# A change to a kernel

A Trainium2 kernel in Tile for eight cores. Each change is traced through the code before it is run; then its result is given, and at the end why.

## The inputs

From the reference program:

~~~python
kernel_name = 'mk_seq_preln_d2_jaxref_r8_3d6d4e'
~~~

The reference program's inputs, by name, type and shape, before any split over the cores:

~~~text
L0_attn_x: bfloat16 [1, 2048, 128]
L0_attn_w_qkv: bfloat16 [384, 128]
L0_attn_w_proj: bfloat16 [128, 128]
L0_attn_q_norm_w: bfloat16 [8]
L0_attn_k_norm_w: bfloat16 [8]
L0_ffn_w_freq_real: bfloat16 [128, 128]
L0_ffn_w_freq_imag: bfloat16 [128, 128]
L0_ffn_bias: bfloat16 [128]
L1_attn_Wq: bfloat16 [128, 128]
L1_attn_bq: bfloat16 [128]
L1_attn_Wk: bfloat16 [128, 128]
L1_attn_bk: bfloat16 [128]
L1_attn_Wv: bfloat16 [128, 128]
L1_attn_bv: bfloat16 [128]
L1_attn_Wo: bfloat16 [128, 128]
L1_attn_bo: bfloat16 [128]
L1_attn_stdp: bfloat16 [16]
L1_ffn_Wq: bfloat16 [128, 2560]
L1_ffn_Wkv: bfloat16 [128, 5120]
L1_ffn_Ws: bfloat16 [128, 40]
L1_ffn_Wd: bfloat16 [128, 40]
L1_ffn_Wo: bfloat16 [64, 640]
~~~

## The kernel

This version passes the check below. Parts that the changes do not touch are left out, as marked.

~~~python
import numpy as np
import ml_dtypes
import concourse.bass as bass
from concourse import mybir
from concourse.ap import AP
F32 = mybir.dt.float32
BF = mybir.dt.bfloat16
F16 = mybir.dt.float16
FR = mybir.dt.float32r
ALU = mybir.AluOpType
ACTF = mybir.ActivationFunctionType
AX = mybir.AxisListType
GROUPS = [list(range(8))]
NEG = -30000.0
# ... lines 15 to 22 left out
def bc(ap, shape):
    return ap.to_broadcast(list(shape))
def fast_path(tc, nc, ins, out):
    V, S, G, T, SP = nc.vector, nc.scalar, nc.gpsimd, nc.tensor, nc.sync
    PE_ONLY = {mybir.EngineType.PE}
    S.preload_act_table_set("natural_log_exp_and_others")
# ... lines 29 to 35 stand in the diff
    c_, s_ = np.cos(ang), np.sin(ang)
    cs_np = np.concatenate([c_, c_, s_, s_], 1).astype(np.float32).reshape(16, 128, 16).transpose(1, 0, 2).copy()
    n = np.arange(128)
    th = 2 * np.pi * ((n[:, None] * n[None]) % 128) / 128
    blk = np.kron(np.eye(16), np.ones((8, 8)))
    c0_np = np.cos(th)
    c0_np[0, :] = 0.0
    dft_np = np.concatenate([np.cos(th), np.sin(th), blk, ident_np, c0_np, ident_np - 1.0 / 128], 1).astype(np.float32)
    perm_np = np.zeros((48, 112), np.float32)
# ... lines 45 to 47 left out
            perm_np[g * 8 + d, 32 + g * 8 + d] = 1.0
            perm_np[g * 8 + (d + 4) % 8, 64 + g * 8 + d] = -1.0 if d < 4 else 1.0
    for d in range(16):
        perm_np[32 + d, 96 + d] = 1.0
    perm_np[0:16, 32:96] *= 8.0 ** -0.5
    cst_d = nc.inline_tensor(cst_np, "k_cst")
# ... lines 54 to 63 stand in the diff
        xs = cp.tile([128, 16, 128], BF, name="xs")
        xv = x[0].rearrange("(t p) d -> p t d", p=128)
        SP.dma_start(out=xs[:, 0:4, :], in_=xv[:, 0:4, :])
        pid = SP.partition_id()
        w3 = cp.tile([48, 128], BF, name="w3")
# ... lines 69 to 75 stand in the diff
        qn_, kn_ = ins["L0_attn_q_norm_w"], ins["L0_attn_k_norm_w"]
        S.dma_start(out=cst[:], in_=cst_d[:])
        S.dma_start(out=perm[:], in_=perm_d[:])
        for s in range(3):
            SP.dma_start(out=w3[16 * s:16 * s + 16, :], in_=wq3[s, bass.ds(pid * 16, 16), :])
        SP.dma_start(out=wcol[0:16, :], in_=AP(qn_.tensor, 0, [[0, 2], [1, 8], [1, 1]]))
        SP.dma_start(out=wcol[16:32, :], in_=AP(kn_.tensor, 0, [[0, 2], [1, 8], [1, 1]]))
        S.dma_start(out=xs[:, 4:8, :], in_=xv[:, 4:8, :])
        SP.dma_start(out=cs_sb[:], in_=cs_d[:])
        SP.dma_start(out=qkw[:, 0, :], in_=qn_.partition_broadcast(128))
        SP.dma_start(out=qkw[:, 1, :], in_=kn_.partition_broadcast(128))
        SP.dma_start(out=fold[:], in_=fold_d[:])
        for c in range(2, 4):
            S.dma_start(out=xs[:, 4 * c:4 * c + 4, :], in_=xv[:, 4 * c:4 * c + 4, :])
        dft = cp.tile([128, 768], F32, name="dft")
        SP.dma_start(out=dft[:], in_=dft_d[:])
        sq = {}
        for nm in ["L0_ffn_w_freq_real", "L0_ffn_w_freq_imag", "L0_attn_w_proj", "L1_attn_Wo"]:
            sq[nm] = cp.tile([128, 128], BF, name=nm)
            SP.dma_start(out=sq[nm][:], in_=ins[nm][:, :])
        kvqw = cp.tile([128, 3, 128], BF, name="kvqw")
        for i, nm in enumerate(["L1_attn_Wk", "L1_attn_Wv", "L1_attn_Wq"]):
            SP.dma_start(out=kvqw[:, i, :], in_=ins[nm][:, :])
        bia = cp.tile([128, 5, 128], BF, name="bia")
        for i, nm in enumerate(["L0_ffn_bias", "L1_attn_bk", "L1_attn_bv", "L1_attn_bq", "L1_attn_bo"]):
# ... lines 101 to 103 left out
        SP.dma_start(out=stdb[:], in_=AP(std.tensor, 0, [[1, 16], [0, 8], [1, 1]]))
        xo = cp.tile([128, 2, 128], BF, name="xo")
        SP.dma_start(out=xo[:], in_=x[0][bass.ds(pid * 256, 256), :].rearrange("(a p) d -> p a d", a=2))
        wcf = cp.tile([128, 960], BF, name="wcf")
        SP.dma_start(out=wcf[:, 0:320], in_=ins["L1_ffn_Wkv"][:, bass.ds(pid * 320, 320)])
        SP.dma_start(out=wcf[:, 320:640], in_=ins["L1_ffn_Wq"][:, :])
        SP.dma_start(out=wcf[:, 640:960], in_=ins["L1_ffn_Wkv"][:, bass.ds(pid * 320 + 2560, 320)])
        wgb = cp.tile([128, 80], BF, name="wgb")
        SP.dma_start(out=wgb[:, 0:40], in_=ins["L1_ffn_Wd"][:, :])
        SP.dma_start(out=wgb[:, 40:80], in_=ins["L1_ffn_Ws"][:, :])
        wos = cp.tile([128, 3, 128], BF, name="wos")
        G.memset(wos[:], 0.0)
        wo5 = ins["L1_ffn_Wo"].rearrange("d (e m) -> d e m", e=5)
# ... lines 117 to 142 stand in the diff
        G.memset(epsc[:, 0:1], 1e-5)
        G.memset(epsc[:, 1:2], 1e-6)
        G.memset(epsc[:, 2:3], 1.0)
        wpT = cp.tile([128, 128], F32, name="wpT")
        woT = cp.tile([128, 128], F32, name="woT")
        kvqT = cp.tile([128, 384], F32, name="kvqT")
        Mf = cp.tile([128, 128], F32, name="Mf")
        wg = cp.tile([128, 80], F32, name="wg")
        wgc = cp.tile([128, 80], F32, name="wgc")
        Os = cp.tile([128, 8, 16, 2], F32, name="Os")
        recs = cp.tile([128, 48], F32, name="recs")
        with tc.psum_pool(name="psA", bufs=1) as ps, tc.manual_schedule(engines=PE_ONLY):
# ... lines 155 to 161 stand in the diff
            V.reduce_sum(wm[:], w3[:], axis=AX.X)
            V.tensor_scalar(wm[:], wm[:], 1.0 / 128, None, ALU.mult)
            wc = cp.tile([48, 128], F32, name="wc")
            V.tensor_scalar(wc[:], w3[:], wm[:], None, ALU.subtract)
            wcw = cp.tile([48, 128], F32, name="wcw")
            V.tensor_scalar(wcw[0:32, :], wc[0:32, :], wcol[0:32, :], None, ALU.mult)
            def weights_T():
                pw = misc()
# ... lines 170 to 174 left out
            wcT = cp.tile([128, 2, 112], F16, name="wcT")
# ... lines 176 to 178 left out
            def prep_x(c):
                pt = xtile(BF)
                for i in range(4):
                    T.transpose(pt[:, i * 128:(i + 1) * 128], xs[:, 4 * c + i, :], ident)
                S.copy(xT[:, c * 512:(c + 1) * 512], pt[:, 0:512])
# ... lines 184 to 190 left out
            def prep_z(c):
                cv = ve[:, 4 * c:4 * c + 4]
                z = misc()
                zv = z[:, 0:448].rearrange("p (t f) -> p t f", t=4)
                for i in range(4):
                    tok = xT[:, (4 * c + i) * 128:(4 * c + i + 1) * 128]
                    for k in range(2):
                        T.matmul(zv[:, i, :], tok, wcT[:, k, :], start=(k == 0), stop=(k == 1))
                sqv = wk.tile([128, 4, 32], F32, name="sqv")
                S.activation(sqv[:], zv[:, :, 0:32], ACTF.Square)
                ss = wk.tile([128, 4, 4], F32, name="ss")
                V.tensor_reduce(ss[:], sqv[:].rearrange("p t (g d) -> p t g d", d=8), AX.X, ALU.add)
                ee = wk.tile([128, 4], F32, name="ee")
                G.tensor_scalar(ee[:], cv, 1e-6, None, ALU.mult)
                uu = wk.tile([128, 5, 4], F32, name="uu")
                V.scalar_tensor_tensor(uu[:, 0:4, :], ss[:], 0.125, bc(ee[:].unsqueeze(2), [128, 4, 4]), ALU.mult, ALU.add)
                G.tensor_copy(uu[:, 4, :], cv)
                S.activation(uu[:], uu[:], ACTF.Ln)
                rr = wk.tile([128, 5, 4], F32, name="rr")
                S.activation(rr[:], uu[:], ACTF.Exp, scale=-0.5)
                m1 = wk.tile([128, 4, 4, 8], F32, name="m1")
                m2 = wk.tile([128, 4, 4, 8], F32, name="m2")
                csl = cs_sb[:, 4 * c:4 * c + 4, :].unsqueeze(2)
                V.tensor_tensor(m1[:], zv[:, :, 32:64].rearrange("p t (g d) -> p t g d", d=8),
                                bc(csl[:, :, :, 0:8], [128, 4, 4, 8]), ALU.mult)
                V.tensor_tensor(m2[:], zv[:, :, 64:96].rearrange("p t (g d) -> p t g d", d=8),
                                bc(csl[:, :, :, 8:16], [128, 4, 4, 8]), ALU.mult)
                V.tensor_tensor(m1[:], m1[:], m2[:], ALU.add)
                qn = wk.tile([128, 4, 4, 8], F32, name="qn")
                V.tensor_tensor(qn[:], m1[:], bc(rr[:, 0:4, :].unsqueeze(3), [128, 4, 4, 8]), ALU.mult)
                sg4 = stg[:, 4 * c:4 * c + 4]
                V.tensor_copy(sg4[:, :, :, 0:8], qn[:])
                V.tensor_tensor(sg4[:, :, :, 24:32], qn[:], sg4[:, :, :, 0:8], ALU.subtract)
                G.tensor_copy(sg4[:, :, 0:2, 16:24], sg4[:, :, 0:2, 0:8])
                G.tensor_copy(sg4[:, :, 2:4, 8:16], sg4[:, :, 2:4, 0:8])
                G.tensor_copy(sg4[:, :, 0:2, 8:16], sg4[:, :, 0:2, 24:32])
                G.tensor_copy(sg4[:, :, 2:4, 16:24], sg4[:, :, 2:4, 24:32])
                vf = wk.tile([128, 4, 2, 8], F32, name="vf")
                V.tensor_tensor(vf[:], zv[:, :, 96:112].rearrange("p t (h d) -> p t h d", h=2),
                                bc(rr[:, 4, :].unsqueeze(2).unsqueeze(3), [128, 4, 2, 8]), ALU.mult)
                G.tensor_copy(va4[:, 4 * c:4 * c + 4, :, 0:8], vf[:])
                G.tensor_tensor(va4[:, 4 * c:4 * c + 4, :, 9:17], vf[:], va4[:, 4 * c:4 * c + 4, :, 0:8], ALU.subtract)
# ... lines 233 to 250 stand in the diff
                    T.matmul(pw_[:, 0:384], ident, cst[:, 0:384], start=True, stop=True)
            prep_z(0)
            prep_x(2)
# ... lines 254 to 266 stand in the diff
            kvqf = cp.tile([128, 3, 128], F32, name="kvqf")
            kvqm = cp.tile([128, 3], F32, name="kvqm")
            Cc, Sc, C0 = dft[:, 0:128], dft[:, 128:256], dft[:, 512:640]
            def side0():
                G.tensor_copy(wr[:, 0, :], sq["L0_ffn_w_freq_real"][:])
                G.tensor_copy(wr[:, 1, :], sq["L0_ffn_w_freq_imag"][:])
                G.tensor_scalar(wr[:, 2, :], wr[:, 0, :], -1.0, None, ALU.mult)
                G.tensor_copy(wg[:], wgb[:])
                G.tensor_copy(sg1[:], stdb[:])
# ... lines 276 to 398 stand in the diff
            def atile(dtype=F32):
                return ps.tile([128, 512 if dtype == F32 else 1024], dtype, name="A", tag="A", bufs=6)
            def warm(src, n):
# ... lines 402 to 412 stand in the diff
                rs = wk.tile([128, 2], F32, name="lrs", bufs=4)
                for a in range(2):
                    V.bn_stats(st[:, a, :], src[:, a, :])
                    V.bn_aggr(mv[:, a, :], st[:, a, :])
                S.activation(rs[:], mv[:, :, 1], ACTF.Ln, bias=epsc[:, 0:1])
                S.activation(rs[:], rs[:], ACTF.Exp, scale=-0.5)
                return mv, rs
            def rowsT(src, nm, dst=None):
                pt = atile()
                for a in range(2):
                    T.transpose(pt[:, a * 128:(a + 1) * 128], src[:, a, :], identf)
                xT_ = cp.tile([128, 256], F32, name=nm)
                S.copy(xT_[:], pt[:, 0:256])
                return xT_
            pa = atile()
            pav = pa[:, 0:256].rearrange("p (a d) -> p a d", a=2)
            ptO = atile()
            orf = OR0[:].rearrange("p r f -> p (r f)")
            for a in range(2):
                T.transpose(ptO[:, a * 128:(a + 1) * 128], orf[:, a::2], identf)
            oT = cp.tile([128, 256], F32, name="oT")
            S.copy(oT[:], ptO[:, 0:256])
            for a in range(2):
                T.matmul(pav[:, a, :], oT[:, a * 128:(a + 1) * 128], wpT[:], start=True, stop=True)
# ... lines 437 to 439 left out
            warm(x1[:, 0, :], 3)
            _, r1 = stats(x1)
            x1b = cp.tile([128, 2, 128], F32, name="x1b")
            G.tensor_tensor(x1b[:], x1[:], bc(bia[:, 0:1, :], [128, 2, 128]), ALU.add)
            pa = atile()
            x2 = cp.tile([128, 2, 128], F32, name="x2")
            for a in range(2):
                T.matmul(pa[:, a * 128:(a + 1) * 128], x1T[:, a * 128:(a + 1) * 128], Mf[:], start=True, stop=True)
            for a in range(2):
                V.scalar_tensor_tensor(x2[:, a, :], pa[:, a * 128:(a + 1) * 128], r1[:, a:a + 1], x1b[:, a, :], ALU.mult, ALU.add)
            warm(x1T[:, 0:128], 3)
            x2T = rowsT(x2, "x2T")
            warm(x2[:, 0, :], 3)
            _, r2 = stats(x2)
            x2b = cp.tile([128, 2, 128], F32, name="x2b")
            G.tensor_tensor(x2b[:], x2[:], bc(bia[:, 4:5, :], [128, 2, 128]), ALU.add)
            pkv = atile()
            for a in range(2):
                T.matmul(pkv[:, a * 256:(a + 1) * 256], x2T[:, a * 128:(a + 1) * 128], kvqT[:, 0:256], start=True, stop=True)
            pq = atile()
            for a in range(2):
                T.matmul(pq[:, a * 128:(a + 1) * 128], x2T[:, a * 128:(a + 1) * 128], kvqT[:, 256:384], start=True, stop=True)
# ... lines 462 to 467 left out
            S.activation(ke[:], kvu[:, :, 0:128], ACTF.Exp)
# ... lines 469 to 472 left out
            pkk = atile()
# ... lines 474 to 478 left out
            S.copy(kvs[:, 8:9], pkk[:, 128:129])
            V.tensor_reduce(kvs[:, 0:8], kvm[:].rearrange("p (h v) -> p v h", v=8), AX.X, ALU.add)
# ... lines 481 to 488 left out
            S.activation(qe[:], qu[:], ACTF.Exp)
# ... lines 490 to 494 left out
            warm(q2r[:, 0, :], 6)
            kva = cp.tile([128, 9], F32, name="kva")
            V.tensor_reduce(kva[:], kvr[:].rearrange("p r f -> p f r"), AX.X, ALU.add)
            kvb = cp.tile([128, 2, 128], F32, name="kvb")
            V.tensor_scalar(kvb[:, 1, :], blkm, kva[:, 8:9], None, ALU.mult)
            V.tensor_tensor(kvb[:, 0, :].rearrange("p (h v) -> p h v", v=8), blkm.rearrange("p (h v) -> p h v", v=8),
                            bc(kva[:, 0:8].unsqueeze(1), [128, 16, 8]), ALU.mult)
            pd = atile()
            T.matmul(pd[:, 0:256], kvb[:, 1, :], q2[:], start=True, stop=True)
            pn = atile()
            T.matmul(pn[:, 0:256], kvb[:, 0, :], q2[:], start=True, stop=True)
            dd = cp.tile([128, 256], F32, name="dd")
            S.activation(dd[:], pd[:, 0:256], ACTF.Ln, bias=epsc[:, 1:2])
            S.activation(dd[:], dd[:], ACTF.Exp, scale=-1.0)
            aT = cp.tile([128, 256], F32, name="aT")
            V.tensor_tensor(aT[:], pn[:, 0:256], dd[:], ALU.mult)
            pa = atile()
            for a in range(2):
                T.matmul(pa[:, a * 128:(a + 1) * 128], aT[:, a * 128:(a + 1) * 128], woT[:], start=True, stop=True)
# ... lines 514 to 516 left out
            warm(x3[:, 0, :], 2)
# ... lines 518 to 521 left out
            pt = atile(BF)
            for a in range(2):
                T.transpose(pt[:, a * 128:(a + 1) * 128], xh[:, a, :], ident)
            h3b = cp.tile([128, 256], BF, name="h3b")
            V.tensor_copy(h3b[:], pt[:, 0:256])
# ... lines 527 to 531 left out
            pl = atile()
# ... lines 533 to 536 left out
            for a in range(2):
                T.matmul(pl[:, a * 80:(a + 1) * 80], x3T[:, a * 128:(a + 1) * 128], wgc[:], start=True, stop=True)
            for a in range(2):
                S.activation(sgf[:, a * 80:(a + 1) * 80], pl[:, a * 80:(a + 1) * 80], ACTF.Exp, scale=nr3[:, a:a + 1])
            S.activation(sgf, sgf, ACTF.Ln, bias=epsc[:, 2:3])
            S.activation(sgf, sgf, ACTF.Exp, scale=-1.0)
# ... lines 543 to 567 left out
        with tc.psum_pool(name="psD", bufs=1) as ps:
            def misc(dtype=F32):
                return ps.tile([128, 512 if dtype == F32 else 1024], dtype, name="Z", tag="Z", bufs=1)
            def prep1(n, tt):
                G5 = wk.tile([128, 15, 64], BF, name="G5", bufs=3)
                for half, ns in ((0, 8), (1, 7)):
                    p = ps.tile([128, 512], F32, name="PJ", tag="PJ", bufs=2)
                    T.matmul(p[:, 0:ns * 64], XTf[:, tt * 128:(tt + 1) * 128], wcf[:, half * 512:half * 512 + ns * 64], start=True, stop=True)
                    V.tensor_tensor(G5[:, 8 * half:8 * half + ns, :], p[:, 0:ns * 64].rearrange("p (s d) -> p s d", d=64),
                                    bc(gt[:, tt, 8 * half:8 * half + ns].unsqueeze(2), [128, ns, 64]), ALU.mult)
                g3 = G5[:].rearrange("p (g e) d -> p g e d", g=3)
                t1 = wk.tile([128, 3, 2, 64], BF, name="t1", bufs=3)
                V.tensor_tensor(t1[:], g3[:, :, 0:2, :], g3[:, :, 2:4, :], ALU.add)
                t2 = wk.tile([128, 3, 64], BF, name="t2", bufs=3)
                G.tensor_tensor(t2[:], t1[:, :, 0, :], t1[:, :, 1, :], ALU.add)
                G.tensor_tensor(W3[:, tt, 0:192].rearrange("p (g d) -> p g d", g=3), t2[:], g3[:, :, 4, :], ALU.add)
            def prep2(n, tt):
                o = misc(BF)
                T.transpose(o[:, 0:128], W3[:, tt, 0:128], ident)
                S.copy(KQ[0:64, tt, 0, :], o[0:64, 0:128])
                S.copy(KQ[0:64, tt, 1, :], o[64:128, 0:128])
            accs = {}
            cnt = {}
            def e1(qc, j, st):
                hf, qq = qc // 2, qc % 2
                p = ps.tile([128, 512], F32, name="X", tag="X", bufs=3)
                tq = 8 * qq + hf
                T.matmul(p[:].rearrange("p (a f) -> p a f", a=4), KQ[:, j, 0, :], KQ[:, tq:tq + 7:2, 1, :], start=True, stop=True)
                st["P"] = wk.tile([128, 512], BF, name="PD", bufs=5)
                S.activation(st["P"][:], p[:], ACTF.Exp, scale=0.125)
# ... lines 598 to 602 left out
            def e2(qc, j, st):
                hf, qq = qc // 2, qc % 2
                if qc not in accs:
                    accs[qc] = ps.tile([128, 4, 65], F32, name="acc", tag="acc", bufs=2)
                    T.matmul(accs[qc][:].rearrange("p a d -> p (a d)"), zer[:, 0:128], zer[:, 0:260], start=True, stop=True)
                    cnt[qc] = 0
                for a in range(4):
                    T.matmul(accs[qc][:, a, :], st["P"][:, a * 128:(a + 1) * 128], W3[:, j, 128:193],
                             start=False, stop=True, skip_group_check=True)
                cnt[qc] += 1
                if cnt[qc] == 16:
                    rec = recs[:, 32 + 4 * qc:36 + 4 * qc].unsqueeze(2)
                    V.reciprocal(rec, accs[qc][:, :, 64:65])
                    V.tensor_tensor(oS[hf][:, 4 * qq:4 * qq + 4, 0:64], accs[qc][:, :, 0:64], bc(rec, [128, 4, 64]), ALU.mult)
                    if qq == 1:
                        return lambda: owner(hf)
            def owner(hf):
                if hf == 1:
                    V.tensor_scalar(ok[:, 0, :], recs[:], LO_SUM, None, ALU.is_ge)
                    V.scalar_tensor_tensor(ok[:, 1, :], recs[:], HI_SUM, ok[:, 0, :], ALU.is_le, ALU.mult)
                    V.tensor_reduce(okm[:], ok[:, 1, :], AX.X, ALU.min)
                    V.tensor_copy(oS[1][:, :, 64:66], bc(okm[:].unsqueeze(2), [128, 8, 2]))
# ... lines 625 to 630 left out
                for h in range(8):
                    eng = G if h in (6, 7) else V
                    eng.tensor_tensor(om[:, h, 0:5, :], bc(OR[:, h:h + 1, 0:64], [128, 5, 64]), bc(md[:, hf, h, :].unsqueeze(2), [128, 5, 64]), ALU.mult)
                def fin1():
                    pt = misc()
                    for b in range(3):
                        for k, h in enumerate((0, 1, 2, 6, 3, 4, 7, 5)):
                            T.matmul(pt[:, b * 128:(b + 1) * 128], om[:, h, 2 * b:2 * b + 2, :].rearrange("p e d -> p (e d)"), ident, start=(k == 0), stop=(k == 7))
                    omT = cp.tile([128, 3, 128], BF, name=f"omT{hf}")
                    V.tensor_copy(omT[:].rearrange("p b t -> p (b t)"), pt[:, 0:384])
                    def fin2():
                        py = misc()
# ... lines 643 to 647 left out
                        with tc.collective(replica_groups=GROUPS, shared_outs=[XF[:]], sems=1) as cc:
                            nn = cc.remote_dma_broadcast_einops(XF[:], xf[:], remote_sem=cc.sems[0], repeat="R p f -> S p R f")
                            cc.wait_inc(cc.sems[0], nn, acquire=[XF[:]])
                        SP.dma_start(out=xfin[:, :, hf, :], in_=XF[:])
                        if hf == 1:
                            okr = cp.tile([128, 2], BF, name="okr")
                            V.tensor_reduce(okr[:, 0:1], OR[:, :, 64], AX.X, ALU.min)
                            pb = misc()
                            T.matmul(pb[0:1, 0:1], okr[:, 0:1], cst[:, 384:385], start=True, stop=True)
                            V.tensor_scalar(bad[:], pb[0:1, 0:1], 127.5, None, ALU.is_lt)
                    return fin2
                return fin1
            tiles = [2 * r for r in range(8)] + [2 * r + 1 for r in range(8)]
            done = []
            queue = []
            pend = []
            later = []
            clock = [0.0]
            def emit_e():
                qc, j = queue.pop(0)
# ... lines 668 to 670 left out
                pend.append((qc, j, st))
                drain(2)
                while later and later[0][0] <= clock[0]:
                    f = later.pop(0)[1]()
                    if f is not None:
                        later.append((clock[0] + 4.0, f))
            def drain(keep):
                while len(pend) > keep:
                    f = e2(*pend.pop(0))
                    if f is not None:
                        later.append((clock[0] + 1.0, f))
            prep1(0, tiles[0])
            prep1(1, tiles[1])
            for n, tt in enumerate(tiles):
# ... lines 685 to 687 left out
                done.append(tt)
# ... lines 689 to 696 left out
                for _ in range(2 if n < 8 else 3):
# ... lines 698 to 703 left out
            while later:
                f = later.pop(0)[1]()
                if f is not None:
                    later.append((0, f))
        flag = nc.values_load(bad[0:1, 0:1], min_val=0, max_val=1)
    return flag
def true_max_path(tc, nc, ins, out):
    V, S, G, T, SP = nc.vector, nc.scalar, nc.gpsimd, nc.tensor, nc.sync
    x = ins["L0_attn_x"]
    ident_np = np.eye(128, dtype=ml_dtypes.bfloat16)
    maskT_np = np.where(np.arange(128)[:, None] > np.arange(128)[None, :], NEG, 0.0)
    mask_np = maskT_np.T
    cst_np = np.concatenate([ident_np.astype(np.float32), maskT_np, mask_np], 1).astype(ml_dtypes.bfloat16)
    t = np.arange(2048, dtype=np.float32)
    fr = (32.0 ** (-np.arange(0, 8, 2, dtype=np.float32) / 8)).astype(np.float32)
    ang = (t[:, None] * fr[None]).astype(np.float32)
    cs = np.concatenate([np.cos(ang), np.sin(ang)], 1).astype(np.float32)
    cs_np = cs.reshape(16, 128, 8).transpose(1, 0, 2).copy()
    n = np.arange(128)
    th = 2 * np.pi * ((n[:, None] * n[None]) % 128) / 128
    blk = np.kron(np.eye(16), np.ones((8, 8)))
    dft_np = np.concatenate([np.cos(th), np.sin(th), blk], 1).astype(np.float32)
    cst_d = nc.inline_tensor(cst_np, "sk_cst")
    cs_d = nc.inline_tensor(cs_np, "sk_cs")
    dft_d = nc.inline_tensor(dft_np, "sk_dft")
    pid = SP.partition_id()
    with tc.sbuf_pool(name="cp", bufs=1) as cp, tc.sbuf_pool(name="wk", bufs=2) as wk, \
            tc.psum_pool(name="ps", bufs=2) as ps:
        def ptile(dtype=F32):
            return ps.tile([128, 1536 if dtype == F32 else 3072], dtype, name="S", tag="S", bufs=2)
        def atile(dtype=F32):
            return ps.tile([128, 512 if dtype == F32 else 1024], dtype, name="A", tag="A", bufs=2)
# ... lines 736 to 738 left out
        cst = cp.tile([128, 384], BF, name="cst")
        SP.dma_start(out=xs[:, 0:4, :], in_=xv[:, 0:4, :])
        S.dma_start(out=cst[:], in_=cst_d[:])
# ... lines 742 to 745 left out
        S.dma_start(out=cs_sb[:], in_=cs_d[:])
        qkw = cp.tile([128, 2, 8], BF, name="qkw")
        S.dma_start(out=qkw[:, 0, :], in_=ins["L0_attn_q_norm_w"].partition_broadcast(128))
        S.dma_start(out=qkw[:, 1, :], in_=ins["L0_attn_k_norm_w"].partition_broadcast(128))
        for c in range(1, 4):
            SP.dma_start(out=xs[:, 4 * c:4 * c + 4, :], in_=xv[:, 4 * c:4 * c + 4, :])
        dft = cp.tile([128, 384], F32, name="dft")
        SP.dma_start(out=dft[:], in_=dft_d[:])
        sq = {}
        for nm in ["L0_attn_w_proj", "L0_ffn_w_freq_real", "L0_ffn_w_freq_imag", "L1_attn_Wq", "L1_attn_Wk", "L1_attn_Wv", "L1_attn_Wo"]:
            sq[nm] = cp.tile([128, 128], BF, name=nm)
            SP.dma_start(out=sq[nm][:], in_=ins[nm][:, :])
        bia = cp.tile([128, 4, 128], BF, name="bia")
        for i, nm in enumerate(["L0_ffn_bias", "L1_attn_bk", "L1_attn_bv", "L1_attn_bo"]):
            SP.dma_start(out=bia[:, i, :], in_=ins[nm].partition_broadcast(128))
        bqs = cp.tile([128, 2], BF, name="bqs")
        SP.dma_start(out=bqs[:, 0:1], in_=ins["L1_attn_bq"].unsqueeze(1))
        std = ins["L1_attn_stdp"]
        SP.dma_start(out=bqs[:, 1:2], in_=AP(std.tensor, 0, [[1, 16], [0, 8], [1, 1]]))
        xo = cp.tile([128, 2, 128], BF, name="xo")
        SP.dma_start(out=xo[:], in_=x[0][bass.ds(pid * 256, 256), :].rearrange("(p a) d -> p a d", a=2))
        wcat = cp.tile([128, 3, 320], BF, name="wcat")
        SP.dma_start(out=wcat[:, 0, :], in_=ins["L1_ffn_Wq"][:, :])
        SP.dma_start(out=wcat[:, 1, :], in_=ins["L1_ffn_Wkv"][:, bass.ds(pid * 320, 320)])
        SP.dma_start(out=wcat[:, 2, :], in_=ins["L1_ffn_Wkv"][:, bass.ds(pid * 320 + 2560, 320)])
        wgb = cp.tile([128, 80], BF, name="wgb")
        SP.dma_start(out=wgb[:, 0:40], in_=ins["L1_ffn_Wd"][:, :])
        SP.dma_start(out=wgb[:, 40:80], in_=ins["L1_ffn_Ws"][:, :])
        wg = cp.tile([128, 80], F32, name="wg")
        G.tensor_copy(wg[:], wgb[:])
# ... lines 776 to 778 left out
        SP.dma_start(out=wos[0:64, :, :], in_=wo5[:, 0:5:2, :])
        SP.dma_start(out=wos[64:128, 0:2, :], in_=wo5[:, 1:4:2, :])
        ident = cst[:, 0:128]
        ident16 = cp.tile([128, 128], F16, name="ident16")[:]
        G.tensor_copy(ident16, ident)
        identf = cp.tile([128, 128], F32, name="identf")[:]
        G.tensor_copy(identf, ident)
        maskT = cst[:, 128:256]
        maskq = cst[:, 256:384]
        ones = cp.tile([128, 128], BF, name="ones")
        G.memset(ones[:], 1.0)
        QT = cp.tile([128, 2048], F16, name="QT")
        KT = [cp.tile([128, 2048], F16, name=f"KT{h}") for h in range(2)]
        stg = cp.tile([128, 16, 128], F16, name="stg")
        va = cp.tile([128, 16, 2, 20], BF, name="va")
        for tl in (QT, KT[0], KT[1]):
            G.memset(tl[:], 0.0)
        G.memset(stg[:], 0.0)
        G.memset(va[:], 1.0)
        def evac_transpose(dst, src, w=128):
            dt = src.dtype
            pt = atile(dt)
            T.transpose(pt[0:dst.shape[0], 0:w], src, (ident16 if dt == F16 else ident)[0:src.shape[0], 0:src.shape[0]])
            V.tensor_copy(dst, pt[0:dst.shape[0], 0:w])
        wm = cp.tile([48, 1], F32, name="wm")
        V.reduce_sum(wm[:], w3[:], axis=AX.X)
# ... lines 805 to 807 left out
        wch = cp.tile([48, 2, 128], F16, name="wch")
        V.tensor_copy(wch[:, 0, :], wc[:])
        V.tensor_tensor(wch[:, 1, :], wc[:], wch[:, 0, :], ALU.subtract)
        wcT = cp.tile([128, 2, 48], F16, name="wcT")
# ... lines 812 to 820 left out
        for qk in range(2):
            for h in range(2):
                g = qk * 2 + h
                for s in range(2):
                    sl = slice(4 * s, 4 * s + 4)
                    so = slice(4 - 4 * s, 8 - 4 * s)
                    G.tensor_tensor(TA[:, :, g, sl], cs_sb[:, :, 0:4], bc(wsc[:, qk:qk + 1, sl], [128, 16, 4]), ALU.mult)
# ... lines 828 to 832 left out
        for c in range(4):
            pt = atile(BF)
# ... lines 835 to 886 left out
            pt2 = atile(F16)
# ... lines 888 to 903 left out
        sg1 = cp.tile([128, 1], F32, name="sg1")
# ... lines 905 to 909 left out
        V.tensor_scalar(wT["L1_attn_Wo"][:], pto[:, 0:128], sg1[:], None, ALU.mult)
        wr = cp.tile([128, 3, 128], F32, name="wr")
# ... lines 912 to 914 left out
        Cc, Sc = dft[:, 0:128], dft[:, 128:256]
        uv = cp.tile([128, 2, 128], F32, name="uv")
        pu = atile()
# ... lines 918 to 923 left out
        pm = atile()
        T.matmul(pm[:, 0:128], uv[:, 0, :], Cc, start=True, stop=False)
        T.matmul(pm[:, 0:128], uv[:, 1, :], Sc, start=False, stop=True)
        Mf = cp.tile([128, 128], F32, name="Mf")
# ... lines 928 to 942 left out
        for c in range(4):
            for h in range(2):
                for qt in range(4 * c, 4 * c + 4):
# ... lines 946 to 948 left out
                    for k0 in range(0, nk, 1536):
                        k1 = min(nk, k0 + 1536)
                        def emit(p, k0=k0, k1=k1, qsl=qsl, h=h, nk=nk):
                            for kk in range(k0, k1, 512):
                                ke = min(kk + 512, k1)
                                last = ke == nk
# ... lines 955 to 959 left out
            banks = []
# ... lines 961 to 967 left out
            acc = atile()
            av = acc[:, 0:256].rearrange("p (h t d) -> p h t d", h=2, t=4)
            first = True
            for g0 in range(0, len(banks), 3):
                grp = banks[g0:g0 + 3]
# ... lines 973 to 981 left out
                P = wk.tile([128, 1536], F16, name="P", bufs=3)
                W = 512 * len(grp)
                S.activation(P[:, 0:W], p[:, 0:W], ACTF.Exp)
                for b, bank in enumerate(grp):
                    for (h, j, off, qt0, w) in bank:
                        for a in range(w // 128):
                            po = b * 512 + off + a * 128
# ... lines 989 to 998 left out
            pt = atile()
# ... lines 1000 to 1006 left out
        def layernorm_T(src, nm):
# ... lines 1008 to 1012 left out
            rs = wk.tile([128, 2], F32, name="lrs")
# ... lines 1014 to 1019 left out
            pt = atile()
# ... lines 1021 to 1163 left out
        for c in range(4):
# ... lines 1165 to 1173 left out
            acc = atile()
            av = acc[:, 0:264].rearrange("p (t d) -> p t d", t=4)
            first = True
            for g0 in range(0, 16, 3):
# ... lines 1178 to 1183 left out
                P = wk.tile([128, 1536], BF, name="P", bufs=3)
                W = 512 * len(js)
                S.activation(P[:, 0:W], p[:, 0:W], ACTF.Exp, scale=0.125)
                for b, j in enumerate(js):
                    for a in range(4):
                        po = b * 512 + a * 128
# ... lines 1190 to 1198 left out
            for a in range(4):
                pt = atile(BF)
# ... lines 1201 to 1212 left out
        py = atile()
# ... lines 1214 to 1221 left out
        SP.dma_start(out=out[0].rearrange("(r p a) d -> p r (a d)", r=8, a=2), in_=XF[:])
# ... lines 1223 to 1228 left out
~~~

## The check

Each version is built for the chip and then run in the instruction-level simulator with its race detector on. The run must end, and the outputs must be finite and agree with the reference within bounds. A version can fail by a data race, a semaphore race, a deadlock, NaN or inf, wrong values, a read of memory that it has not written, or a refusal by the build. The simulator fills memory that was never written with NaN and refuses most reads of bytes that still belong to an earlier tile. Tile gives a tile its slot at its first write; tiles of one tag take their slots in the order in which the code first writes them, while other ready work may be reordered; a deadlock over slots is found when the kernel is built.

## Change 1, to the kernel above

~~~diff
--- before.py
+++ after.py
@@ -29,7 +29,8 @@
     x = ins["L0_attn_x"]
     ident_np = np.eye(128, dtype=np.float32)
     maskT_np = np.where(np.arange(128)[:, None] > np.arange(128)[None, :], NEG, 0.0)
-    cst_np = np.concatenate([ident_np, maskT_np, maskT_np.T, np.ones((128, 2))], 1).astype(ml_dtypes.bfloat16)
+    keep_np = np.where(np.arange(128)[:, None] > np.arange(128)[None, :], 0.0, 1.0)
+    cst_np = np.concatenate([ident_np, keep_np, maskT_np.T, np.ones((128, 2))], 1).astype(ml_dtypes.bfloat16)
     t = np.arange(2048, dtype=np.float32)
     fr = (32.0 ** (-np.arange(0, 8, 2, dtype=np.float32) / 8)).astype(np.float32)
     ang = (t[:, None] * fr[None]).astype(np.float32)
@@ -54,10 +55,10 @@
     cs_d = nc.inline_tensor(cs_np, "k_cs")
     dft_d = nc.inline_tensor(dft_np, "k_dft")
     perm_d = nc.inline_tensor(perm_np, "k_perm")
-    one_d = nc.inline_tensor(np.ones((1, 2048), np.float16), "k_one")
-    fold_np = np.zeros((17, 9), np.float32)
-    fold_np[0:9, 0:9] = np.eye(9)
-    fold_np[9:17, 0:8] += np.eye(8)
+    fold_np = np.zeros((128, 18), np.float32)
+    for m_ in range(4):
+        for i_ in range(17):
+            fold_np[32 * m_ + i_, 9 * (m_ // 2) + i_ % 9] = 1.0
     fold_d = nc.inline_tensor(fold_np, "k_fold")
     zero_d = nc.inline_tensor(np.zeros((64, 4096), ml_dtypes.bfloat16), "k_zero")
     with tc.sbuf_pool(name="cp", bufs=1) as cp, tc.sbuf_pool(name="wk", bufs=2) as wk:
@@ -69,7 +70,7 @@
         cst = cp.tile([128, 386], BF, name="cst")
         perm = cp.tile([48, 112], F32, name="perm")
         cs_sb = cp.tile([128, 16, 16], F32, name="cs_sb")
-        fold = cp.tile([17, 9], F32, name="fold")
+        fold = cp.tile([128, 18], F32, name="fold")
         qkw = cp.tile([128, 2, 8], BF, name="qkw")
         wcol = cp.tile([48, 1], BF, name="wcol")
         wq3 = ins["L0_attn_w_qkv"].rearrange("(s r) d -> s r d", s=3)
@@ -117,26 +118,27 @@
         SP.dma_start(out=wos[0:64, :, :], in_=wo5[:, 0:5:2, :])
         SP.dma_start(out=wos[64:128, 0:2, :], in_=wo5[:, 1:4:2, :])
         ident = cst[:, 0:128]
-        maskT = cst[:, 128:256]
+        keep = cst[:, 128:256]
         maskq = cst[:, 256:384]
         blkm = dft[:, 256:384]
         identf = dft[:, 384:512]
         QT = cp.tile([128, 2048], F16, name="QT")
-        KT = [cp.tile([128, 2048], F16, name=f"KT{h}") for h in range(2)]
-        stg = cp.tile([128, 16, 4, 32], F16, name="stg")
-        va = cp.tile([128, 40 * 17], FR, name="va")
-        va4 = va[:, 0:544].rearrange("p (t h f) -> p t h f", t=16, h=2)
-        onef = cp.tile([128, 40 * 17], F32, name="onef")
+        KT = cp.tile([128, 2048], F16, name="KT")
+        stg = cp.tile([128, 16, 4, 64], F16, name="stg")
+        va = cp.tile([128, 784], FR, name="va")
+        va4 = va[:, 96:640].rearrange("p (t h f) -> p t h f", t=16, h=2)
+        onef = cp.tile([128, 784], F32, name="onef")
         mc = cp.tile([128, 128], F16, name="mc")
-        for tl in (QT, KT[0], KT[1]):
-            V.memset(tl[:], 0.0)
-        for h in range(2):
-            SP.dma_start(out=KT[h][64 + h:65 + h, :], in_=one_d[:])
+        oh2 = [cp.tile([128, 512], F32, name=f"oh{i}") for i in range(2)]
+        V.memset(stg[:], 0.0)
+        V.memset(stg[:, :, 2:4, 32:33], 1.0)
         KQ = cp.tile([128, 16, 2, 128], BF, name="KQ")
         SP.dma_start(out=KQ[64:128].rearrange("p t a f -> p (t a f)"), in_=zero_d[:])
         G.memset(onef[:], 1.0)
         G.tensor_copy(va[:], onef[:])
         G.memset(mc[:], 0.0)
+        for i in range(2):
+            G.memset(oh2[i][:], 0.0)
         ident16 = cp.tile([128, 128], F16, name="ident16")[:]
         V.tensor_copy(ident16, ident)
         epsc = cp.tile([128, 3], F32, name="epsc")
@@ -155,7 +157,7 @@
             def xtile(dtype=F32):
                 return ps.tile([128, 1024 if dtype == F32 else 2048], dtype, name="X", tag="X", bufs=2)
             def misc(dtype=F32):
-                return ps.tile([128, 512 if dtype == F32 else 1024], dtype, name="Z", tag="Z", bufs=2)
+                return ps.tile([128, 512 if dtype == F32 else 1024], dtype, name="Z", tag="A", bufs=4)
             zer = cp.tile([128, 272], BF, name="zer")
             G.memset(zer[:], 0.0)
             wm = cp.tile([48, 1], F32, name="wm")
@@ -233,18 +235,21 @@
             def prep_t(c):
                 pt2 = xtile(F16)
                 for i in range(4):
-                    T.transpose(pt2[:, i * 128:(i + 1) * 128], stg[:, 4 * c + i].rearrange("p g f -> p (g f)"), ident16)
+                    T.transpose(pt2[:, i * 128:(i + 1) * 128], stg[:, 4 * c + i, 0:2].rearrange("p g f -> p (g f)"), ident16)
+                    T.transpose(pt2[:, 1024 + i * 128:1152 + i * 128], stg[:, 4 * c + i, 2:4].rearrange("p g f -> p (g f)"), ident16)
                 cc = slice(c * 512, (c + 1) * 512)
-                V.tensor_copy(QT[0:64, cc], pt2[0:64, 0:512])
-                S.copy(KT[0][0:32, cc], pt2[64:96, 0:512])
-                S.copy(KT[1][32:64, cc], pt2[96:128, 0:512])
+                V.tensor_copy(QT[:, cc], pt2[:, 0:512])
+                if c == 0:
+                    S.copy(KT[:, cc], pt2[:, 1024:1536])
+                else:
+                    V.tensor_copy(KT[:, cc], pt2[:, 1024:1536])
             prep_x(0)
             prep_x(1)
             weights_T()
             qkm = cp.tile([128, 4], F32, name="qkm")
             V.tensor_reduce(qkm[:, 0:2], qkw[:], AX.X, ALU.max, apply_absolute_value=True)
             V.tensor_scalar(qkm[:, 2:3], qkm[:, 0:1], qkm[:, 1:2], -0.6 * 8.0 ** 0.5, ALU.mult, ALU.mult)
-            V.tensor_scalar(QT[64:96, 128:2048], QT[64:96, 128:2048], qkm[64:96, 2:3], None, ALU.add)
+            V.tensor_copy(stg[:, 1:16, 0:2, 32], bc(qkm[:, 2:3].unsqueeze(1), [128, 15, 2]))
             def warm(n):
                 pw_ = xtile()
                 for _ in range(n):
@@ -254,13 +259,6 @@
             prep_z(1)
             prep_x(3)
             warm(6)
-            def tr_w(dst, src, scale=None):
-                pt = misc(BF if src.dtype == BF else F32)
-                T.transpose(pt[:, 0:128], src, ident if src.dtype == BF else identf)
-                if scale is None:
-                    S.copy(dst, pt[:, 0:128])
-                else:
-                    S.activation(dst, pt[:, 0:128], ACTF.Copy, scale=scale)
             sg1 = cp.tile([128, 1], F32, name="sg1")
             wr = cp.tile([128, 3, 128], F32, name="wr")
             uv = cp.tile([128, 2, 128], F32, name="uv")
@@ -276,123 +274,104 @@
                 S.activation(sg1[:], sg1[:], ACTF.Exp, scale=-1.0)
                 G.tensor_scalar(sg1[:], sg1[:], 1.0, None, ALU.add)
                 V.reciprocal(sg1[:], sg1[:])
-                for i in range(3):
-                    S.activation(kvqf[:, i, :], kvqw[:, i, :], ACTF.Copy, accum_out=kvqm[:, i:i + 1])
+                V.tensor_reduce(kvqm[:], kvqw[:], AX.X, ALU.add)
                 G.tensor_scalar(kvqm[:], kvqm[:], 1.0 / 128, None, ALU.mult)
                 G.tensor_tensor(kvqf[:], kvqw[:], bc(kvqm[:].unsqueeze(2), [128, 3, 128]), ALU.subtract)
-                tr_w(wpT[:], sq["L0_attn_w_proj"][:])
-            def side1():
-                pu = misc()
-                T.matmul(pu[:, 0:128], wr[:, 0, :], C0, start=True, stop=False)
-                T.matmul(pu[:, 0:128], wr[:, 1, :], Sc, start=False, stop=True)
-                T.matmul(pu[:, 128:256], wr[:, 1, :], C0, start=True, stop=False)
-                T.matmul(pu[:, 128:256], wr[:, 2, :], Sc, start=False, stop=True)
-                S.copy(uv[:, 0, :], pu[:, 0:128])
-                S.activation(uv[:, 1, :], pu[:, 128:256], ACTF.Copy, scale=-1.0)
-            def side2():
-                pm = misc()
-                T.matmul(pm[:, 0:128], uv[:, 0, :], Cc, start=True, stop=False)
-                T.matmul(pm[:, 0:128], uv[:, 1, :], Sc, start=False, stop=True)
-                S.activation(Mf[:], pm[:, 0:128], ACTF.Copy, scale=1.0 / 128)
-            def side3():
-                pg = misc()
-                T.matmul(pg[:, 0:80], dft[:, 640:768], wg[:], start=True, stop=True)
-                S.copy(wgc[:], pg[:, 0:80])
-            sides = [side0, side1, side2, side3,
-                     lambda: tr_w(kvqT[:, 0:128], kvqf[:, 0, :]),
-                     lambda: tr_w(kvqT[:, 128:256], kvqf[:, 1, :]),
-                     lambda: tr_w(kvqT[:, 256:384], kvqf[:, 2, :]),
-                     lambda: tr_w(woT[:], sq["L1_attn_Wo"][:], sg1[:])]
             def first_rows():
                 pm0 = xtile()
                 for h in range(2):
-                    T.matmul(pm0[:, h * 512:h * 512 + 128], QT[:, 0:128], KT[h][:, 0:128], start=True, stop=True)
+                    T.matmul(pm0[:, h * 512:h * 512 + 128], QT[64 * h:64 * h + 64, 0:128], KT[64 * h:64 * h + 64, 0:128], start=True, stop=True)
+                for h in range(2):
                     T.matmul(pm0[:, h * 512:h * 512 + 128], ident, maskq, start=False, stop=True, skip_group_check=True)
-                V.tensor_reduce(mc[:, 64:66], pm0[:].rearrange("p (h k) -> p h k", h=2)[:, :, 0:128], AX.X, ALU.max, negate=True)
+                V.tensor_reduce(mc[:, 32:97:64], pm0[:].rearrange("p (h k) -> p h k", h=2)[:, :, 0:128], AX.X, ALU.max, negate=True)
                 pt0 = misc(F16)
                 T.transpose(pt0[:, 0:128], mc[:], ident16)
-                V.tensor_copy(QT[64:66, 0:128], pt0[64:66, 0:128])
-            accs_ = {}
-            def score(c, h, grp):
+                V.tensor_copy(QT[32:33, 0:128], pt0[32:33, 0:128])
+                V.tensor_copy(QT[96:97, 0:128], pt0[96:97, 0:128])
+            accs_ = []
+            def score(c, grp):
                 p = xtile()
                 W = 0
-                for b, bank in enumerate(grp):
-                    for (j, off, q0, w) in bank:
-                        o = p[:, b * 512 + off:b * 512 + off + w]
-                        T.matmul(o, KT[h][:, j * 128:(j + 1) * 128], QT[:, c * 512 + q0:c * 512 + q0 + w], start=True, stop=True)
-                        if j >= 4 * c:
-                            T.matmul(o[:, 0:128], ident, maskT, start=False, stop=True, skip_group_check=True)
-                        W = max(W, b * 512 + off + w)
-                P = wk.tile([128, 1024], FR, name="P", bufs=4)
-                S.activation(P[:, 0:W], p[:, 0:W], ACTF.Exp)
+                for (j, off, q0, w) in grp:
+                    for h in range(2):
+                        hs = slice(64 * h, 64 * h + 64)
+                        T.matmul(p[:, h * 512 + off:h * 512 + off + w], KT[hs, j * 128:(j + 1) * 128],
+                                 QT[hs, c * 512 + q0:c * 512 + q0 + w], start=True, stop=True)
+                    W = max(W, off + w)
+                P = wk.tile([128, 2, 512], FR, name="P", bufs=6)
+                S.activation(P[:, :, 0:W], p[:].rearrange("p (h f) -> p h f", h=2)[:, :, 0:W], ACTF.Exp)
+                for (j, off, q0, w) in grp:
+                    if j >= 4 * c:
+                        V.scalar_tensor_tensor(P[:, :, off:off + 128], P[:, :, off:off + 128], 3e38,
+                                               bc(keep.unsqueeze(1), [128, 2, 128]), ALU.min, ALU.mult)
                 return P
-            def values(c, h, grp, P):
-                for b, bank in enumerate(grp):
-                    for (j, off, q0, w) in bank:
-                        if j == 0:
-                            accs_[h] = ps.tile([128, 512], F32, name=f"acc{h}", tag=f"acc{h}", bufs=1)
-                        v0 = (2 * j + h) * 17
-                        T.matmul(accs_[h][:, q0:q0 + w], va[:, v0:v0 + 128], P[:, b * 512 + off:b * 512 + off + w],
-                                 start=(j == 0), stop=True, skip_group_check=True)
-            pos = {}
-            def gather_heads(c, h):
-                oh = wk.tile([17, 512], F32, name="oh", bufs=3)
-                if c == 3:
-                    S.copy(oh[:, 0:256], accs_[h][0:17, 0:256])
-                    V.tensor_copy(oh[:, 256:512], accs_[h][0:17, 256:512])
-                else:
-                    V.tensor_copy(oh[:], accs_[h][0:17, :])
+            def values(c, grp, P):
+                for (j, off, q0, w) in grp:
+                    if j == 0:
+                        accs_[:] = [ps.tile([128, 512], F32, name="acc", tag="A", bufs=4) for _ in range(4)]
+                    for h in range(2):
+                        for half in range(2):
+                            m = 2 * h + half
+                            ks = slice(64 * half, 64 * half + 64)
+                            v0 = 96 + (2 * j + h) * 17 - 32 * m
+                            T.matmul(accs_[m][:, q0:q0 + w], va[ks, v0:v0 + 128], P[ks, h, off:off + w],
+                                     start=(j == 0), stop=True, skip_group_check=True)
+            def gather_heads(c):
+                oh = oh2[c % 2]
+                for m in range(4):
+                    rs = slice(32 * m, 32 * m + 17)
+                    if c == 3 and m % 2:
+                        S.copy(oh[rs, :], accs_[m][rs, :])
+                    else:
+                        V.tensor_copy(oh[rs, :], accs_[m][rs, :])
                 def fold_mm():
-                    if h == 0:
-                        pos[c] = wk.tile([128, 4, 9], F32, name="po0")
-                    po = misc()
-                    pov = po[:, 0:36].rearrange("p (t f) -> p t f", t=4)
+                    po = xtile()
+                    pov = po[:, 0:72].rearrange("p (t h f) -> p t h f", t=4, h=2)
                     for t_ in range(4):
-                        T.matmul(pov[:, t_, :], oh[:, t_ * 128:(t_ + 1) * 128], fold[:], start=True, stop=True)
-                    rv = recs[:, 8 * c:8 * c + 8].rearrange("p (t h f) -> p t h f", t=4, h=2)[:, :, h, :]
-                    V.reciprocal(rv, pov[:, :, 8:9])
+                        T.matmul(po[:, t_ * 18:t_ * 18 + 18], oh[:, t_ * 128:(t_ + 1) * 128], fold[:], start=True, stop=True)
+                    rv = recs[:, 8 * c:8 * c + 8].rearrange("p (t h f) -> p t h f", t=4, h=2)
+                    V.reciprocal(rv, pov[:, :, :, 8:9])
                     for a in range(2):
-                        V.tensor_tensor(Os[:, 2 * c:2 * c + 2, 8 * h:8 * h + 8, a], pov[:, a::2, 0:8], bc(rv[:, a::2], [128, 2, 8]), ALU.mult)
+                        V.tensor_tensor(Os[:, 2 * c:2 * c + 2, :, a].rearrange("p s (h d) -> p s h d", h=2),
+                                        pov[:, a::2, :, 0:8], bc(rv[:, a::2], [128, 2, 2, 8]), ALU.mult)
                 return fold_mm
             seq = []
             for c in range(4):
-                for h in range(2):
-                    banks = [[(j, 0, 0, 512)] for j in range(4 * c + 1)]
-                    banks.append([(4 * c + 1, 0, 128, 384), (4 * c + 3, 384, 384, 128)])
-                    banks.append([(4 * c + 2, 0, 256, 256)])
-                    gl = [banks[g:g + 2] for g in range(0, len(banks), 2)]
-                    for k, grp in enumerate(gl):
-                        seq.append((c, h, grp, k == len(gl) - 1))
-            hooks = {4: [lambda: prep_t(1)], 6: [lambda: prep_t(2)], 9: [lambda: prep_t(3)],
-                     3: [lambda: prep_z(2)], 2: []}
-            for k, f in enumerate(sides):
-                hooks.setdefault(13 + 2 * k, []).append(f)
+                gl = [[(j, 0, 0, 512)] for j in range(4 * c + 1)]
+                gl.append([(4 * c + 1, 0, 128, 384), (4 * c + 3, 384, 384, 128)])
+                gl.append([(4 * c + 2, 0, 256, 256)])
+                for k, grp in enumerate(gl):
+                    seq.append((c, grp, k == len(gl) - 1))
+            hooks = {2: [lambda: prep_t(1)], 5: [lambda: prep_t(2)], 11: [lambda: prep_t(3)]}
             prep_t(0)
             first_rows()
             prep_z(2)
             prep_z(3)
-            hooks = {k: [f for f in v] for k, v in hooks.items() if k != 3}
+            side0()
             pend, folds = [], []
+            hold = [0]
             def retire():
-                c, h, grp, last, P = pend.pop(0)
-                values(c, h, grp, P)
+                c, grp, last, P = pend.pop(0)
+                values(c, grp, P)
                 if last:
-                    folds.append([2, gather_heads(c, h)])
-            for k, (c, h, grp, last) in enumerate(seq):
+                    folds.append([3, gather_heads(c)])
+                    hold[0] = 2
+            for k, (c, grp, last) in enumerate(seq):
                 for f in hooks.pop(k, []):
                     f()
-                pend.append((c, h, grp, last, score(c, h, grp)))
-                if len(pend) > 2:
-                    retire()
+                pend.append((c, grp, last, score(c, grp)))
+                if hold[0]:
+                    hold[0] -= 1
+                else:
+                    for _ in range(2):
+                        if len(pend) > 2 and not hold[0]:
+                            retire()
                 for f in folds:
                     f[0] -= 1
                 while folds and folds[0][0] <= 0:
                     folds.pop(0)[1]()
             while pend:
                 retire()
-            for k in sorted(hooks):
-                for f in hooks[k]:
-                    f()
             for f in folds:
                 f[1]()
         with tc.psum_pool(name="psR", bufs=1) as ps, tc.manual_schedule(engines=PE_ONLY):
@@ -402,11 +381,42 @@
                 pw_ = ps.tile([128, 512], F32, name="W", tag="W", bufs=1)
                 for _ in range(n):
                     T.matmul(pw_[:, 0:128], identf, src, start=True, stop=True)
-            warm(Os[:, 0:4].rearrange("p s f a -> p (s f a)"), 8)
             OR0 = cp.tile([128, 8, 32], F32, name="OR0")
             with tc.collective(replica_groups=GROUPS, shared_outs=[OR0[:]], sems=1) as cc:
                 nn = cc.remote_dma_broadcast_einops(OR0[:], Os[:].rearrange("p s f a -> p (s f a)"), remote_sem=cc.sems[0], rearrange="R p (S f) -> S p R f")
                 cc.wait_inc(cc.sems[0], nn, acquire=[OR0[:]])
+            def tr_w(dst, src, scale=None):
+                pt = atile(BF if src.dtype == BF else F32)
+                T.transpose(pt[:, 0:128], src, ident if src.dtype == BF else identf)
+                if scale is None:
+                    S.copy(dst, pt[:, 0:128])
+                else:
+                    S.activation(dst, pt[:, 0:128], ACTF.Copy, scale=scale)
+            def side1():
+                pu = atile()
+                T.matmul(pu[:, 0:128], wr[:, 0, :], C0, start=True, stop=False)
+                T.matmul(pu[:, 0:128], wr[:, 1, :], Sc, start=False, stop=True)
+                T.matmul(pu[:, 128:256], wr[:, 1, :], C0, start=True, stop=False)
+                T.matmul(pu[:, 128:256], wr[:, 2, :], Sc, start=False, stop=True)
+                S.copy(uv[:, 0, :], pu[:, 0:128])
+                S.activation(uv[:, 1, :], pu[:, 128:256], ACTF.Copy, scale=-1.0)
+            def side2():
+                pm = atile()
+                T.matmul(pm[:, 0:128], uv[:, 0, :], Cc, start=True, stop=False)
+                T.matmul(pm[:, 0:128], uv[:, 1, :], Sc, start=False, stop=True)
+                S.activation(Mf[:], pm[:, 0:128], ACTF.Copy, scale=1.0 / 128)
+            def side3():
+                pg = atile()
+                T.matmul(pg[:, 0:80], dft[:, 640:768], wg[:], start=True, stop=True)
+                S.copy(wgc[:], pg[:, 0:80])
+            sides = [lambda: tr_w(wpT[:], sq["L0_attn_w_proj"][:]), side1, side3, side2,
+                     lambda: tr_w(kvqT[:, 0:128], kvqf[:, 0, :]),
+                     lambda: tr_w(kvqT[:, 128:256], kvqf[:, 1, :]),
+                     lambda: tr_w(kvqT[:, 256:384], kvqf[:, 2, :]),
+                     lambda: tr_w(woT[:], sq["L1_attn_Wo"][:], sg1[:])]
+            for f in sides:
+                f()
+            warm(Os[:, 0:4].rearrange("p s f a -> p (s f a)"), 3)
             def stats(src):
                 st = wk.tile([128, 2, 6], F32, name="lst")
                 mv = wk.tile([128, 2, 2], F32, name="lmv")
~~~

### Trace

1. Hunks in order.
 - Constants: `keep_np` (0/1) replaces `maskT_np` in columns 128:256 of `cst`. `one_d` goes, and `fold` grows from [17,9] to [128,18].
 - Buffers: one `KT` replaces two. `stg` has 64 columns per group, `va`/`onef` 784 columns, and `oh2` is two zeroed [128,512] F32 tiles. The memsets of QT and KT go.
 - PSUM psA: `misc` moves to tag "A", bufs=4.
 - `prep_t`: two transposes per token tile, full-height copies into QT and KT. The `qkm` shift goes into `stg` column 32.
 - `tr_w` and side1 to side3 move into psR; `side0` loses a transpose and the accumulator activations.
 - `first_rows`, `score`, `values`, `gather_heads`, the sequence, hooks and retire loop are rewritten with 64-row operands.
 - psR: sides run after the collective's code; warm count 8 becomes 3.

2. PSUM space in psA. Tag X has 2 × 4 KiB, so 4 banks; tag A has 4 × 2 KiB, so 4 banks. That makes 8, exactly the partition. `acc0`, `acc1` and the old Z tag are no longer named in the printed code.

3. Are QT and KT read unwritten now that their memsets are gone? `V.tensor_copy(QT[:, cc], pt2[:, 0:512])` fills all 128 rows, and KT takes `pt2[:, 1024:1536]`. `pt2` is 2048 F16, so column 1024 begins the second bank, and four 128-wide transposes fill 1024:1536. Their source is `stg`, zeroed whole by `V.memset(stg[:], 0.0)`. Score for c=0 runs after `prep_t(0)`. c=1 starts at k=3 with `prep_t(1)` at k=2; c=2 starts at k=10 with the hook at 5; c=3 starts at k=21 with the hook at 11. Every block is written first.

4. Does the added row carry the shift? After the transpose, row 64h+f holds column f of head h. Keys have 1.0 at f=32. Queries of tiles 1 to 15 have `qkm` there: out `stg[:, 1:16, 0:2, 32]` is [128,15,2], and the broadcast source has the same shape. Tile 0 keeps 0, so `first_rows` sees unshifted scores. It writes the negated maxima to `mc[:, 32:97:64]`, columns 32 and 96, transposes, and copies rows 32 and 96 into QT. Both are legal quadrant starts, and both meet KT's rows of ones. Columns 33 to 63 are zero.

5. Mask after the exponential. `keep` is 0 where the key partition exceeds the query column. For c=1: j=4 has off 0, q0 0; j=5 off 0, q0 128; j=7 off 384, q0 384; j=6 off 0, q0 256. Each first 128 columns are the diagonal block. Could an unmasked exponential be infinite? Normalised q and k with the shift of 0.6 of the bound leave a small exponent for moderate norm weights, and min 3e38 precedes the product, so an infinity would not become NaN. The operands are FR and broadcast BF in SBUF, both from partition 0, so no quadrant mismatch arises. V writes P in place after S, with a tracked dependency.

6. Row tiles and banks. The Trainium skill's PSUM page says writes from different row tiles into one bank at once collide. Score: h=0 uses rows 0 to 63 and writes `p[:, 0+off...]`, the first bank; h=1 uses rows 64 to 127 and writes the second. A second j in the group returns each half to its own bank. Values: m = 2h+half, with `half` choosing the rows, so accumulators 0 and 2 take only the lower rows and 1 and 3 only the upper. No accumulator bank sees two row tiles.

7. `first_rows` mixes 64-row matmuls with a full-height identity matmul in the same bank. The full tile occupies the row groups of the earlier one, and the tensor engine page has matmuls start and complete in program order. The identity into bank 0 comes after h=1's matmul, and that writes bank 1. The Trainium skill measures collisions between row tiles of one tiling mode only, so this is the least-supported place, though no two disjoint row tiles share a bank here. Accumulation: one `start=True` per bank, then an add over the same 128 columns.

8. Index range of `va`. v0 = 96+(2j+h)*17−32m. Lowest is j=0, m=3: 17. Highest is j=15, m=0: 606, ending at 734. Both lie inside 784, and all of it is set from `onef`. Output rows 32m to 32m+16 receive columns 96+17(2j+h) onward, which is exactly `va4` of (j,h). Other rows hold unused finite sums.

9. Fold. Copies take `rs` of 17 rows from 32m, within one quadrant. Other rows of `oh2` stay zero from the G memsets, so K=128 reads no unwritten bytes. `fold` row 32m+i goes to column 9*(m//2)+i%9: i=9..16 lands on 0..7, as in the old matrix, and m 0,1 feed head 0 while m 2,3 feed head 1. `pov` is [128,4,2,9]; reciprocal shapes are [128,4,2,1]; `Os[:, 2c:2c+2, :, a]` split (h d) is [128,2,2,8], matching `pov[:, a::2, :, 0:8]`. The order in `recs` is still (t,h).

10. Slots over time. k=0,1,2 leave pend at 2 after one retire. k=4 retires the last group of c=0, so hold=2; k=5 gives pend 3, k=6 gives 4, k=7 gives 5, then two retires. Five live P tiles against bufs=6. Tag A: the last misc user is before the loop, for the hooks contain only `prep_t`, on X. The four accumulators of c+1 wait for the copies of c, which were emitted at the retire before them. The fold takes an X slot, freed by an exponential that waits only on earlier PE work. `oh2[0]` is rewritten at c=2, long after fold 0 was emitted. No cycle appears in PE order.

11. Moved sides. `side0` writes `wr`, `wg`, `sg1` and `kvqf` before the loop; `kvqm` is now a V reduction [128,3] from [128,3,128]. In psR, `uv` is written by side1 before side2, and `wpT`, `Mf`, `kvqT`, `woT`, `wgc` come before their readers. Each atile is evacuated, so six slots turn over. `warm(Os...)` and the broadcast both only read Os. OR0 is still acquired by the unchanged wait.

12. SBUF grows by about 6.5 KiB (P +8, stg +4, KT −4, oh −2, small tiles); the full total cannot be formed. Whether omitted lines use `maskT`, `one_d` or the list `KT` is not visible; the printed users are all converted.

13. Weighing: no fault follows from the printed lines. The riskiest new access is the 64-row matmul in the value accumulation, closed by `accs_[m]` with `m = 2 * h + half`, which gives each bank one row tile. The residual doubt is the mode mix in `first_rows` and the unseen space total. The forecast is that the version should pass.

Verdict before the run: it passes the check (chance of passing: 80 in 100).

### Result

The version produced NaN or inf.

~~~text
concourse.bass_interp.WorkerFailure: Worker process crashed during simulation: 1 (exit code 1), 2 (exit code 1), 3 (exit code 1), 5 (exit code 1), 6 (exit code 1), 7 (exit code 1), 8 (exit code 1)
Worker 1 raised bass_rust.NonfiniteError: dt.float32@X_484_set:[[1024, 128], [1, 1024]]_acted has 44 nonfinite elements, 0.0335693359375%
(The other workers' errors are in this exception's `raised`, and on stderr.)
~~~

## Trying a fix

Worker 1 reports 44 nonfinite elements in the activation's result over an X tile, 128 by 1024; 44 of 131072 is the printed percentage. That extent fits `score`'s `ACTF.Exp`. So few values suggest data-dependent overflow. Change 1 removed the `maskT` matmul before the exponential. In tile 0, `first_rows` puts the negated maximum over causal keys into QT rows 32 and 96, so a future key can exceed that maximum by twice the norm bound. Step 5 applied the 0.6-bound shift, which only tiles 1 to 15 carry. `ALU.min` with 3e38 comes after the exponential and cannot prevent its infinity. A repair must bound diagonal scores first. Clamping all diagonal blocks at 88 covers the same slip elsewhere and keeps `keep` and the 64-row matmuls.

~~~diff
--- before.py
+++ after.py
@@ -299,4 +299,8 @@
                                  QT[hs, c * 512 + q0:c * 512 + q0 + w], start=True, stop=True)
                     W = max(W, off + w)
+                pv = p[:].rearrange("p (h f) -> p h f", h=2)
+                for (j, off, q0, w) in grp:
+                    if j >= 4 * c:
+                        V.tensor_scalar(pv[:, :, off:off + 128], pv[:, :, off:off + 128], 88.0, None, ALU.min)
                 P = wk.tile([128, 2, 512], FR, name="P", bufs=6)
                 S.activation(P[:, :, 0:W], p[:].rearrange("p (h f) -> p h f", h=2)[:, :, 0:W], ACTF.Exp)
~~~

The exponential of 88 is about 1.65e38, below the float32 maximum, and `keep` then zeroes every future key. Causal scores in tile 0 stay near or below zero, so their values do not change. The clamp writes F32 in PSUM in place, on tracked dependencies, and adds no tile or slot. Unclamped off-diagonal scores kept their old form. Remaining risks are a hidden fault in the 64-row tiling, the values or the races. Chance of passing: 77 in 100.

The patched version passed the check.

The run confirms that bounding the diagonal scores before `ACTF.Exp` clears the message; it was not run on a chip. The patch removes the infinity that the checker refuses. By the code's own arithmetic it only quiets the check for forbidden keys: without it `ALU.min` and `keep` already turn their infinity into 0. It gives up exactness for allowed diagonal scores above 88, which it clamps too, and puts a VectorE operation between the matmuls and the exponential. By the code's arithmetic tile 0 needs the clamp most; the clamp on the other diagonal blocks was not tested alone.

## Why change 1 failed

The deciding rule comes from the message and the fp32 range: the simulator refuses an activated value that is not finite, and an exponential overflows once its argument exceeds about 88.7. What follows, `ALU.min` with 3e38 and the product with `keep`, is not considered. Before the change the `ident, maskT` matmul lowered forbidden scores by about 30000 before Exp, so they gave 0. On a chip only the checker's objection would be missing: by the code's own arithmetic, `min` turns inf into 3e38 and `keep` turns that into 0 (not run).

The trace in hindsight. Step 5 went wrong. It asked the right question, "Could an unmasked exponential be infinite?", and closed it with "the shift of 0.6 of the bound leave a small exponent". Step 4 had just recorded that "Tile 0 keeps 0" and that `first_rows` supplies negated maxima instead. Step 13 carried the error on and left the exponent out of its residual doubts.

With P = `qkm[:, 0:1]` times `qkm[:, 1:2]`, scores lie roughly within ±2.83 P. Tiles 1 to 15 can keep at most about 1.13 P, but in tile 0 a forbidden key can exceed the allowed maximum by up to 5.66 P. Query 0 shows it best: its maximum is over a single key.

Step 5 also assumed moderate weights, and reasoned that an infinity "would not become NaN". The check refuses inf on the way, and `ALU.min` with 3e38 was a sign that inf was expected. The slot, index and fold counts of steps 8 to 10 hold on recounting. The doubt in step 7 was not the fault: the patched version leaves that code alone and passes.

To carry over. When a mask is moved from before an exponential to after it, check for each block that its shift bounds the masked-out scores too. A maximum taken over allowed keys does not, and a later clamp comes too late for a checker of intermediate values.
